# A change to a kernel

A Trainium2 kernel in Tile. Each change is traced through the code before it is run; then its result is given, and at the end why.

## The inputs

From the reference program:

~~~python
kernel_name = 'mk_perceiver_d4_seqx_r4_52ba4f'
~~~

The reference program's inputs, by name, type and shape:

~~~text
x: float32 [16, 64, 256]
ctx_1024: float32 [16, 1601, 256]
mask_BxSxS2_bk1: bool [16, 64, 1601]
mask_1xSxS2_ff0: float32 [1, 64, 1601]
L0_attn_wq: float32 [256, 64]
L0_attn_bq: float32 [64]
L0_attn_wqc: float32 [64, 128]
L0_attn_bqc: float32 [128]
L0_attn_wqr: float32 [256, 128]
L0_attn_bqr: float32 [128]
L0_attn_wkv: float32 [256, 64]
L0_attn_bkv: float32 [64]
L0_attn_wkr: float32 [256, 128]
L0_attn_bkr: float32 [128]
L0_attn_wkc: float32 [64, 128]
L0_attn_bkc: float32 [128]
L0_attn_wv: float32 [64, 256]
L0_attn_bv: float32 [256]
L0_attn_wo: float32 [256, 256]
L0_attn_bo: float32 [256]
L0_ffn_Wg: float32 [8, 256]
L0_ffn_W1: float32 [8, 682, 256]
L0_ffn_W2: float32 [8, 682, 256]
L0_ffn_W3: float32 [8, 256, 682]
L1_xattn_Wq: float32 [256, 512]
L1_xattn_Wk: float32 [256, 512]
L1_xattn_Wv: float32 [256, 512]
L1_xattn_Wo: float32 [512, 256]
L1_xattn_bo: float32 [256]
L1_attn_w_qkv: float32 [768, 256]
L1_attn_b_qkv: float32 [768]
L1_attn_w_out: float32 [256, 256]
L1_attn_b_out: float32 [256]
L1_ffn_w1: float32 [1024, 256]
L1_ffn_conv_w: float32 [1024, 1, 3]
L1_ffn_conv_b: float32 [1024]
L1_ffn_w2: float32 [256, 1024]
L2_xattn_kernel_q: float32 [1, 1, 256, 256]
L2_xattn_kernel_k: float32 [1, 1, 256, 256]
L2_xattn_kernel_v: float32 [1, 1, 256, 256]
L2_xattn_bias_q: float32 [256]
L2_xattn_bias_k: float32 [256]
L2_xattn_bias_v: float32 [256]
L2_attn_Wq: float32 [256, 256]
L2_attn_Wk: float32 [256, 256]
L2_attn_Wv: float32 [256, 256]
L2_attn_Wfc: float32 [256, 256]
L2_attn_bfc: float32 [256]
L2_attn_gamma: float32 [256]
L2_attn_beta: float32 [256]
L2_ffn_wg_red: float32 [16, 256]
L2_ffn_wg: float32 [8, 16]
L2_ffn_w1: float32 [8, 256, 1024]
L2_ffn_b1: float32 [8, 1024]
L2_ffn_w2: float32 [8, 1024, 256]
L2_ffn_b2: float32 [8, 256]
L3_attn_cpe1_w: float32 [256, 1, 3]
L3_attn_cpe1_b: float32 [256]
L3_attn_norm1_g: float32 [256]
L3_attn_norm1_b: float32 [256]
L3_attn_in_w: float32 [256, 256]
L3_attn_in_b: float32 [256]
L3_attn_actp_w: float32 [256, 256]
L3_attn_actp_b: float32 [256]
L3_attn_dwc_w: float32 [256, 1, 3]
L3_attn_dwc_b: float32 [256]
L3_attn_qk_w: float32 [256, 512]
L3_attn_qk_b: float32 [512]
L3_attn_lepe_w: float32 [256, 1, 3]
L3_attn_lepe_b: float32 [256]
L3_attn_out_w: float32 [256, 256]
L3_attn_out_b: float32 [256]
L3_attn_cpe2_w: float32 [256, 1, 3]
L3_attn_cpe2_b: float32 [256]
L3_attn_norm2_g: float32 [256]
L3_attn_norm2_b: float32 [256]
L3_attn_fc1_w: float32 [256, 1024]
L3_attn_fc1_b: float32 [1024]
L3_attn_fc2_w: float32 [1024, 256]
L3_attn_fc2_b: float32 [256]
L3_ffn_router_w: float32 [8, 256]
L3_ffn_w1: float32 [8, 256, 1024]
L3_ffn_w2: float32 [8, 1024, 256]
~~~

## The kernel

This version passes the check below. Parts that the changes do not touch are left out, as marked.

~~~python
import math
import numpy as np
import concourse.bass as bass
import concourse.tile as tile
# ... lines 5 to 10 stand in the diff
PSUM = bass.MemoryType.PSUM
P = 128
B, S, D = 16, 64, 256
NT = B * S // P
NTOK = B * S
S2 = 1601
NKT = 13
HALVES = ((0, 1024), (1024, S2 - 1024))
HID0 = 682
# ... lines 20 to 25 stand in the diff
    return min(P, S2 - kt * P)
def _hid0_rows(c):
    return min(P, HID0 - c * P)
def _constants():
    p = np.arange(P)
    cols, at = [], {}
    def put(name, a):
        a = np.asarray(a, np.float64).reshape(P, -1)
        n = sum(c.shape[1] for c in cols)
        at[name] = (n, a.shape[1])
        cols.append(a)
    same = (p[:, None] // S) == (p[None, :] // S)
    put("ident", np.eye(P))
    put("ones", np.ones((P, P)))
# ... lines 40 to 45 stand in the diff
    put("pow", np.broadcast_to(np.array([-0.5, 0.5]), (P, 2)))
    put("cadd", np.where(same & (p[None, :] <= p[:, None]), 0.0, -1.0e30))
    put("cmul", same & (p[:, None] <= p[None, :]))
    put("blk", ((p[:, None] // 16) == (p[None, :] // 16)) / S)
    f = 1.0 / 10000.0 ** (np.arange(0, P, 2) / P)
    ang = np.arange(S)[None, :] * np.concatenate([f, f])[:, None]
    put("cos0", np.cos(ang))
    put("sin0", np.sin(ang) * np.where(p < S, -1.0, 1.0)[:, None])
    th = 1.0 / 10000.0 ** (np.arange(P) / P)
    put("cos3", np.broadcast_to(np.cos(th), (P, P)))
    put("sin3", np.broadcast_to(np.sin(th), (P, P)))
    rot = np.zeros((2, P, P))
    for c in range(2):
        for i in range(S):
            t = th[c * S + i]
            rot[c, 2 * i, 2 * i] = np.cos(t)
            rot[c, 2 * i + 1, 2 * i] = -np.sin(t)
            rot[c, 2 * i, 2 * i + 1] = np.sin(t)
            rot[c, 2 * i + 1, 2 * i + 1] = np.cos(t)
    put("rot3", rot.transpose(1, 0, 2))
    return np.ascontiguousarray(np.concatenate(cols, 1).astype(np.float32)), at
_PVEC = [
# ... lines 68 to 74 stand in the diff
    ("L3_attn_norm2_g", 2), ("L3_attn_norm2_b", 2), ("L3_attn_fc1_b", 8),
]
_BVEC = [
    ("L0_attn_bv", 0), ("L0_attn_bo", 0), ("L1_xattn_bo", 0), ("L1_attn_b_qkv", 512),
    ("L1_attn_b_out", 0), ("L2_xattn_bias_v", 0), ("L2_attn_bfc", 0), ("L3_attn_qk_b", 256),
    ("L3_attn_fc2_b", 0),
]
def _layout(inp):
    a = {k: np.asarray(v) for k, v in inp.items()}
    def t(name, *axes):
        return np.ascontiguousarray(a[name].transpose(axes))
    out = {
        "x": np.ascontiguousarray(a["x"].reshape(NTOK, D)),
        "ctx": np.ascontiguousarray(a["ctx_1024"]),
# ... lines 89 to 97 stand in the diff
        "L1_woutT": t("L1_attn_w_out", 1, 0),
        "L1_w1T": t("L1_ffn_w1", 1, 0),
        "L1_w2T": t("L1_ffn_w2", 1, 0),
        "L2_wgredT": t("L2_ffn_wg_red", 1, 0),
        "L3_routerT": t("L3_ffn_router_w", 1, 0),
    }
    for n in ("q", "k", "v"):
        out[f"L2_k{n}"] = np.ascontiguousarray(a[f"L2_xattn_kernel_{n}"].reshape(D, D))
# ... lines 106 to 116 stand in the diff
        if v.ndim == 3:
            v = v.reshape(-1, P, 3).transpose(1, 0, 2).reshape(P, -1)
        elif v.size < P:
            v = np.concatenate([v, np.zeros(P - v.size, v.dtype)]).reshape(P, 1)
        else:
            v = v.reshape(-1, P).T
        assert v.shape == (P, n), (name, v.shape)
        pv.append(v)
    out["pvec"] = np.ascontiguousarray(np.concatenate(pv, 1))
    out["bvec"] = np.ascontiguousarray(np.concatenate([a[n][o : o + D] for n, o in _BVEC]))
    out["cst"] = _constants()[0]
    return out
class Net:
    def __init__(self, tc, io):
        self.tc, self.nc, self.io = tc, tc.nc, io
        self.flip = 0
        self.fixed = False
    def evac(self, out, in_):
        self.flip ^= 1
        if self.flip:
            self.nc.scalar.copy(out, in_)
        else:
            self.nc.vector.tensor_copy(out, in_)
    def pinned(self, ins):
        if self.fixed:
            self.tc.keep_in_program_order(ins)
    def mm(self, out, lhsT, rhs, start=True, stop=True):
        self.pinned(self.nc.tensor.matmul(out, lhsT, rhs, start=start, stop=stop))
    def tr(self, out, in_):
        n = in_.shape[0]
        self.pinned(self.nc.tensor.transpose(out, in_, self.ident[:n, :n]))
    def psum(self, pool, shape, tag):
        return pool.tile(shape, F32, tag=tag, name=tag)
    def c(self, name):
        o, n = self.cat[name]
        return self.cst[:, o : o + n]
    def pv(self, name):
        o, n = self.pat[name]
        return self.pvec[:, o : o + n]
    def bv(self, i):
        return self.bvec[:, i * D : (i + 1) * D]
    def load_constants(self, pool):
        nc, io = self.nc, self.io
        self.x = pool.tile([P, NT, D], F32, tag="x", name="x")
        nc.sync.dma_start(self.x, io["x"].rearrange("(t p) d -> p t d", p=P))
        self.cat = _constants()[1]
        self.cst = pool.tile([P, io["cst"].shape[1]], F32, tag="cst", name="cst")
        nc.scalar.dma_start(self.cst, io["cst"])
# ... lines 165 to 169 left out
        nc.scalar.dma_start(self.pvec, io["pvec"])
        self.bvec = pool.tile([P, len(_BVEC) * D], F32, tag="bvec", name="bvec")
        nc.scalar.dma_start(self.bvec, io["bvec"].partition_broadcast(P))
        self.gates = pool.tile([P, 2, 2 * E + 16], F32, tag="gates", name="gates")
        for o, n, name in ((0, E, "L0_WgT"), (E, E, "L3_routerT"), (2 * E, 16, "L2_wgredT")):
            nc.scalar.dma_start(
                self.gates[:, :, o : o + n], io[name].rearrange("(c p) n -> p c n", p=P)
            )
        self.b2 = pool.tile([E, D], F32, tag="b2", name="b2")
        nc.scalar.dma_start(self.b2, io["L2_ffn_b2"])
        self.wg2 = pool.tile([E, 16], F32, tag="wg2", name="wg2")
        nc.scalar.dma_start(self.wg2, io["L2_ffn_wg"])
        self.ident = self.c("ident")
    def slot(self, pool, tag, parts):
        n_cols = {"wst": 4096, "stream": 6530}[tag]
        t = pool.tile([P, n_cols], F32, tag=tag, name=tag)
        views, o = [], 0
        for src in parts:
            k, n = src.shape
            full, rest = divmod(k, P)
            nch = full + (rest > 0)
            v = t[:, o : o + nch * n].rearrange("p (c n) -> p c n", n=n)
            if full:
                self.nc.sync.dma_start(
                    v[:, :full, :], src[: full * P, :].rearrange("(c p) n -> p c n", p=P)
                )
            if rest:
                self.nc.sync.dma_start(v[:rest, full, :], src[full * P :, :])
            views.append(v)
            o += nch * n
        assert o <= n_cols
        return views
# ... lines 202 to 204 left out
    def weights(self, *names):
        return self.slot(self.wpool, "wst", [self.io[n] for n in names])
    def layernorm(self, small, src, out, eps=1e-5):
        nc = self.nc
        for h in range(2):
            mv = small.tile([P, 4, 2], F32, tag="mv", name="mv")
            for i in range(4):
                st = small.tile([P, 6], F32, tag="bst", name="bst")
                nc.vector.bn_stats(st, src[:, 4 * h + i, :])
                nc.vector.bn_aggr(mv[:, i, :], st)
            ve = small.tile([P, 4], F32, tag="ve", name="ve")
            nc.vector.tensor_scalar(ve, mv[:, :, 1], eps, None, ALU.add)
            rs = small.tile([P, 4], F32, tag="rs", name="rs")
            nc.gpsimd.tensor_tensor(rs, ve, self.c("pow")[:, 0:1].to_broadcast([P, 4]), ALU.pow)
            for i in range(4):
                nc.vector.tensor_scalar(
                    out[:, 4 * h + i, :], src[:, 4 * h + i, :], mv[:, i, 0:1], rs[:, i : i + 1],
                    ALU.subtract, ALU.mult,
                )
    def to_T(self, pp, tag, src, dst, g=None, b=None):
        for h in range(2):
            for kc in range(2):
                ps = self.psum(pp, [P, 512], tag)
                for i in range(4):
                    self.tr(ps[:, i * P : (i + 1) * P], src[:, 4 * h + i, kc * P : (kc + 1) * P])
                o = dst[:, kc, h * 512 : (h + 1) * 512]
                if g is None:
                    self.evac(o, ps)
                else:
                    self.nc.vector.tensor_scalar(
                        o, ps, g[:, kc : kc + 1], b[:, kc : kc + 1], ALU.mult, ALU.add
                    )
# ... lines 237 to 245 left out
    def norm_T(self, wk, small, pp, tag):
        xn = wk.tile([P, NT, D], F32, tag="xn", name="xn")
        self.layernorm(small, self.x, xn)
        xnT = wk.tile([P, 2, NTOK], F32, tag="xnT", name="xnT")
        self.to_T(pp, tag, xn, xnT)
        return xn, xnT
# ... lines 252 to 256 left out
    def project_T(self, ps, w, xT, cols, tok):
        n = w.shape[1]
        for kc in range(n):
            self.mm(ps, w[:, kc, cols], xT[:, kc, tok], kc == 0, kc == n - 1)
    def project_N(self, ps, xT, t, w, cols=slice(None)):
        n = w.shape[1]
        for kc in range(n):
            self.mm(ps, xT[:, kc, t * P : (t + 1) * P], w[:, kc, cols], kc == 0, kc == n - 1)
    def probs_T(self, sp, pst, Sx, bias, scale, total):
        nc = self.nc
        nc.scalar.activation(Sx, Sx, AF.Exp, bias=bias, scale=scale, accum_out=total)
# ... lines 268 to 279 left out
    def L0_xattn(self, _):
        nc, tc = self.nc, self.tc
        with (
            tc.tile_pool(name="l0x", bufs=1) as wk,
            tc.tile_pool(name="l0xm", bufs=4) as small,
        ):
            Q2 = wk.tile([P, 2, B, 2, S], F32, tag="Q2", name="Q2")
            with (
                tc.tile_pool(name="l0xn", bufs=1) as wn,
                tc.tile_pool(name="l0xn_t", bufs=4, space=PSUM) as pst,
            ):
                _, xnT = self.norm_T(wn, small, pst, "pst")
# ... lines 292 to 297 left out
            with (
# ... lines 299 to 301 left out
                tc.tile_pool(name="l0x_a", bufs=1, space=PSUM) as psa,
            ):
# ... lines 304 to 306 left out
                def prepare(b, kc):
                    if kc == 0:
# ... lines 309 to 314 left out
                        tot = small.tile([P, 8], F32, tag="tot", name="tot")
# ... lines 316 to 385 left out
                def finish(st):
                    b, kc, acc = st["b"], st["kc"], st["acc"]
# ... lines 388 to 405 left out
                def back(t):
                    aT, rec = pairs[t]
                    ps = self.psum(pst, [P, 16, 16], "pst")
                    flat = ps.rearrange("p h d -> p (h d)")
# ... lines 410 to 423 left out
                for u in [(b, kc) for b in range(B) for kc in range(2)] + [None, None]:
                    st = prepare(*u) if u is not None else None
                    for i in range(4):
# ... lines 427 to 446 left out
                        if wait:
                            expo(*wait.pop(0))
# ... lines 449 to 452 left out
    def L1_xattn(self, w):
# ... lines 454 to 456 left out
        G = 4
        with (
            tc.tile_pool(name="l1x", bufs=1) as wk,
            tc.tile_pool(name="l1xm", bufs=4) as small,
            tc.tile_pool(name="l1x_t", bufs=2, space=PSUM) as pst,
        ):
            qT = wk.tile([P, 4, NTOK], F32, tag="qT", name="qT")
            with tc.tile_pool(name="l1xn", bufs=1) as wn:
                _, xnT = self.norm_T(wn, small, pst, "pst")
# ... lines 466 to 472 left out
            with (
                tc.tile_pool(name="l1xs", bufs=2) as sp,
                tc.tile_pool(name="l1x_s", bufs=2, space=PSUM) as pss,
                tc.tile_pool(name="l1x_a", bufs=2, space=PSUM) as psa,
            ):
                for b in range(B):
# ... lines 479 to 496 left out
                    for j in range(4):
# ... lines 498 to 515 left out
                        tot = small.tile([P, 1], F32, tag="tot", name="tot")
                        PT = self.probs_T(sp, pst, Sx, nm, 1.0, tot)
                        acc = self.psum(psa, [P, D], "acc")
# ... lines 519 to 530 left out
                        po = self.psum(pst, [P, S], "pst")
# ... lines 532 to 547 left out
    def L2_xattn(self, w):
# ... lines 549 to 551 left out
        with (
            tc.tile_pool(name="l2x", bufs=1) as wk,
# ... lines 554 to 557 left out
            tc.tile_pool(name="l2x_o", bufs=2, space=PSUM) as pso,
        ):
            _, xnT = self.norm_T(wk, small, pst, "pst")
# ... lines 561 to 568 left out
            for b in range(B):
# ... lines 570 to 610 left out
                if b % 2 == 0:
                    po = self.psum(pso, [P, D], "pso")
# ... lines 613 to 621 left out
    def L3_xattn(self, _):
        nc, tc = self.nc, self.tc
        with (
            tc.tile_pool(name="l3x", bufs=1) as wk,
            tc.tile_pool(name="l3xs", bufs=2) as sp,
            tc.tile_pool(name="l3xm", bufs=4) as small,
        ):
            xnT = wk.tile([P, 2, NTOK], F32, tag="xnT", name="xnT")
            with (
                tc.tile_pool(name="l3xn", bufs=1) as wn,
                tc.tile_pool(name="l3xn_t", bufs=4, space=PSUM) as pst,
            ):
                xn = wn.tile([P, NT, D], F32, tag="xn", name="xn")
                self.layernorm(small, self.x, xn)
                self.to_T(pst, "pst", xn, xnT)
            with (
                tc.tile_pool(name="l3x_s", bufs=7, space=PSUM) as pss,
                tc.tile_pool(name="l3x_a", bufs=1, space=PSUM) as psa,
            ):
# ... lines 641 to 682 left out
                def finish(st):
                    b, kc, acc = st["b"], st["kc"], st["acc"]
# ... lines 685 to 717 left out
        ps = self.psum(pst, [P, 2, P], "pst")
        for kc in range(2):
# ... lines 720 to 722 left out
        py = self.psum(pst, [P, D], "pst")
        for kc in range(2):
# ... lines 725 to 731 left out
    def L0_attn(self, w):
        nc, tc = self.nc, self.tc
        wq, wkv, wqc, wkc, wqr, wkr, wv, wo = w
        H = 16
        with (
            tc.tile_pool(name="l0a", bufs=1) as wk,
# ... lines 738 to 740 left out
            tc.tile_pool(name="l0a_a", bufs=2, space=PSUM) as psa,
        ):
            _, xnT = self.norm_T(wk, small, pst, "pst")
# ... lines 744 to 779 left out
            for t in range(NT):
# ... lines 781 to 802 left out
                tot = small.tile([P, H], F32, tag="tot", name="tot")
# ... lines 804 to 806 left out
                acc = self.psum(psa, [P, H, 16], "acc")
# ... lines 808 to 830 left out
    def L1_attn(self, w):
        nc, tc = self.nc, self.tc
        wqkv, wout = w
        H = 16
        bqkv = self.pv("L1_attn_b_qkv")
        with (
            tc.tile_pool(name="l1a", bufs=1) as wk,
# ... lines 838 to 840 left out
            tc.tile_pool(name="l1a_a", bufs=2, space=PSUM) as psa,
        ):
            _, xnT = self.norm_T(wk, small, pst, "pst")
# ... lines 844 to 859 left out
            for t in range(NT):
                tok = slice(t * P, (t + 1) * P)
                acc = self.psum(psa, [P, H, 17], "acc")
# ... lines 863 to 888 left out
    def L2_attn(self, w):
        nc, tc = self.nc, self.tc
        Wq, Wk, Wv, Wfc = w
        with (
            tc.tile_pool(name="l2a", bufs=1) as wk,
            tc.tile_pool(name="l2as", bufs=2) as sp,
            tc.tile_pool(name="l2am", bufs=4) as small,
            tc.tile_pool(name="l2a_t", bufs=4, space=PSUM) as pst,
        ):
            _, xnT = self.norm_T(wk, small, pst, "pst")
            self.add_bias(6)
            qT = wk.tile([P, 2, NTOK], F32, tag="qT", name="qT")
            kT = wk.tile([P, 2, NTOK], F32, tag="kT", name="kT")
            for dst, wm in ((qT, Wq), (kT, Wk)):
                for c in range(2):
                    for h in range(2):
                        tok = slice(h * 512, (h + 1) * 512)
                        ps = self.psum(pst, [P, 512], "pst")
                        self.project_T(ps, wm, xnT, slice(c * P, (c + 1) * P), tok)
                        self.evac(dst[:, c, tok], ps)
            out = wk.tile([P, NT, D], F32, tag="out", name="out")
            for t in range(NT):
# ... lines 911 to 913 left out
                self.project_N(ps, xnT, t, Wv)
                self.evac(v, ps)
                ps = self.psum(pst, [P, P], "pst")
                for kc in range(2):
                    self.mm(ps, qT[:, kc, tok], kT[:, kc, tok], kc == 0, kc == 1)
# ... lines 919 to 923 left out
                nc.vector.tensor_reduce(nm, Sx, AX.X, ALU.max, negate=True)
                tot = small.tile([P, 1], F32, tag="tot", name="tot")
                nc.scalar.activation(Sx, Sx, AF.Exp, bias=nm, scale=1.0, accum_out=tot)
                rec = small.tile([P, 1], F32, tag="rec", name="rec")
                nc.vector.reciprocal(rec, tot)
                ps = self.psum(pst, [P, P], "pst")
                self.tr(ps, Sx)
                PT = sp.tile([P, P], F32, tag="PT", name="PT")
                self.evac(PT, ps)
                ps = self.psum(pst, [P, D], "pst")
                self.mm(ps, PT, v)
                nc.vector.scalar_tensor_tensor(out[:, t, :], ps, rec, v, ALU.mult, ALU.add)
            self.layernorm(small, out, out)
            oT = wk.tile([P, 2, NTOK], F32, tag="oT", name="oT")
            self.to_T(pst, "pst", out, oT, self.pv("L2_attn_gamma"), self.pv("L2_attn_beta"))
            for t in range(NT):
                ps = self.psum(pst, [P, D], "pst")
                self.project_N(ps, oT, t, Wfc)
                self.add_to_x(t, ps)
    def first_max(self, small, lg, tag):
        nc = self.nc
        shape = [P, NT, E]
        m = small.tile([P, NT, 1], F32, tag=f"m{tag}", name=f"m{tag}")
        nc.vector.tensor_reduce(m, lg, AX.X, ALU.max)
        oh = small.tile(shape, F32, tag=f"oh{tag}", name=f"oh{tag}")
        nc.vector.tensor_tensor(oh, lg, m.to_broadcast(shape), ALU.is_equal)
        nc.vector.scalar_tensor_tensor(
            oh, oh, -float(E), self.c("iota8").unsqueeze(1).to_broadcast(shape), ALU.mult, ALU.add
        )
        lo = small.tile([P, NT, 1], F32, tag=f"lo{tag}", name=f"lo{tag}")
        nc.vector.tensor_reduce(lo, oh, AX.X, ALU.min)
        nc.vector.tensor_tensor(oh, oh, lo.to_broadcast(shape), ALU.is_equal)
        return m, oh
    def top2(self, small, lg):
        nc = self.nc
        shape = [P, NT, E]
        m1, oh1 = self.first_max(small, lg, "a")
        lg2 = small.tile(shape, F32, tag="lg2", name="lg2")
        nc.vector.scalar_tensor_tensor(lg2, oh1, -BIG, lg, ALU.mult, ALU.add)
        m2, oh2 = self.first_max(small, lg2, "b")
        e2 = small.tile([P, NT, 1], F32, tag="e2", name="e2")
        nc.vector.tensor_tensor(e2, m2, m1, ALU.subtract)
        nc.scalar.activation(e2, e2, AF.Exp)
        g1 = small.tile([P, NT, 1], F32, tag="g1", name="g1")
        nc.vector.tensor_scalar(g1, e2, 1.0, None, ALU.add)
        nc.vector.reciprocal(g1, g1)
# ... lines 970 to 983 stand in the diff
            self.project_N(ps[:, t, :], xT, t, w)
# ... lines 985 to 1017 stand in the diff
            tc.tile_pool(name="l0f", bufs=1) as wk,
            tc.tile_pool(name="l0fs", bufs=2) as sp,
            tc.tile_pool(name="l0fm", bufs=1) as small,
            tc.tile_pool(name="l0fb", bufs=4) as stat,
            tc.tile_pool(name="l0f_t", bufs=2, space=PSUM) as pst,
# ... lines 1023 to 1059 stand in the diff
        with (
            tc.tile_pool(name="l2f", bufs=1) as wk,
            tc.tile_pool(name="l2fs", bufs=2) as sp,
# ... lines 1063 to 1072 stand in the diff
            nc.vector.tensor_reduce(nr, sq, AX.X, ALU.add)
            nc.gpsimd.tensor_tensor(nr, nr, self.c("pow")[:E, 1:2], ALU.pow)
            nc.vector.tensor_scalar(nr, nr, 1e-4, None, ALU.max)
            nc.vector.reciprocal(nr, nr)
            wu = small.tile([E, 16], F32, tag="wu", name="wu")
            nc.vector.tensor_scalar(wu, self.wg2, nr, None, ALU.mult)
            ps = self.psum(pst, [P, E], "pst")
            self.tr(ps[:16, :], wu)
            wuT = small.tile([16, 1, E], F32, tag="wuT", name="wuT")
            nc.vector.tensor_copy(wuT[:, 0, :], ps[:16, :])
            xr = small.tile([16, 1, NTOK], F32, tag="xr", name="xr")
            for h in range(2):
                tok = slice(h * 512, (h + 1) * 512)
                ps = self.psum(pst, [P, 512], "pst")
                self.project_T(ps[:16, :], self.gates[:, :, 2 * E : 2 * E + 16], xnT, slice(None), tok)
                nc.vector.tensor_copy(xr[:, 0, tok], ps[:16, :])
            lg = self.gate_logits(small, pst, xr, wuT)
            m, oh = self.first_max(small, lg, "a")
            nc.vector.tensor_tensor(lg, lg, m.to_broadcast(shape), ALU.subtract)
            nc.scalar.activation(lg, lg, AF.Exp)
# ... lines 1093 to 1098 stand in the diff
            for h in range(2):
                ps = self.psum(pst, [P, 512], "pst")
                for i in range(4):
                    self.tr(ps[:E, i * P : (i + 1) * P], gate[:, h * 4 + i, :])
                self.evac(gT[:, h * 512 : (h + 1) * 512], ps[:E, :])
            for t in range(NT):
# ... lines 1105 to 1111 stand in the diff
            tc.tile_pool(name="l3f", bufs=1) as wk,
            tc.tile_pool(name="l3fs", bufs=2) as sp,
# ... lines 1114 to 1144 stand in the diff
        n = wf.shape[1] * P
        a = small.tile([P, 1], F32, tag="wa", name="wa")
        nc.vector.tensor_reduce(a, wf, AX.X, ALU.add, apply_absolute_value=True)
        ps = self.psum(pst, [P, 1], "pst")
        self.mm(ps, self.c("ones"), a)
        m = small.tile([P, 1], F32, tag="wm", name="wm")
        nc.vector.tensor_scalar(m, ps, 1.0 / n, 1e-5, ALU.mult, ALU.max)
        s = small.tile([P, 1], F32, tag="ws", name="ws")
        nc.vector.reciprocal(s, m)
        nc.vector.tensor_scalar(wf, wf, s, MAGIC, ALU.mult, ALU.add)
        nc.vector.tensor_scalar(wf, wf, MAGIC, 1.0, ALU.subtract, ALU.min)
# ... lines 1156 to 1165 left out
    def load_L1_ffn(self):
        return self.weights("L1_w1T", "L1_w2T")
    def L1_ffn(self, w):
        nc, tc = self.nc, self.tc
        w1, w2 = w
        NH = 8
        cw, cb = self.pv("L1_ffn_conv_w"), self.pv("L1_ffn_conv_b")
        with (
            tc.tile_pool(name="l1f", bufs=1) as wk,
            tc.tile_pool(name="l1fs", bufs=2) as sp,
            tc.tile_pool(name="l1fm", bufs=1) as small,
            tc.tile_pool(name="l1fb", bufs=4) as stat,
            tc.tile_pool(name="l1f_t", bufs=4, space=PSUM) as pst,
            tc.tile_pool(name="l1f_o", bufs=2, space=PSUM) as pso,
        ):
            self.quant_weight(small, pst, w1)
            self.quant_weight(small, pst, w2)
            xn = wk.tile([P, NT, D], F32, tag="xn", name="xn")
            self.layernorm(stat, self.x, xn)
            am = small.tile([P, NT], F32, tag="am", name="am")
            nc.vector.tensor_reduce(am, xn, AX.X, ALU.max, apply_absolute_value=True)
            s, inv = self.token_scale(small, am, "x")
            for t in range(NT):
                xt = xn[:, t, :]
                nc.vector.tensor_scalar(xt, xt, s[:, t : t + 1], MAGIC, ALU.mult, ALU.add)
                nc.vector.tensor_scalar(xt, xt, MAGIC, 127.0, ALU.subtract, ALU.min)
                nc.vector.tensor_scalar(xt, xt, -128.0, inv[:, t : t + 1], ALU.max, ALU.mult)
            xT = wk.tile([P, 2, NTOK], F32, tag="xT", name="xT")
            self.to_T(pst, "pst", xn, xT)
            hT = wk.tile([P, NH, NTOK], F32, tag="hT", name="hT")
            for h in range(2):
                tok = slice(h * 512, (h + 1) * 512)
                for c in range(NH):
                    ps = self.psum(pst, [P, 8, S], "pst")
                    self.project_T(
                        ps.rearrange("p b s -> p (b s)"), w1, xT, slice(c * P, (c + 1) * P), tok
                    )
                    o = hT[:, c, tok].rearrange("p (b s) -> p b s", s=S)
# ... lines 1204 to 1211 left out
                    nc.scalar.activation(hT[:, c, tok], hT[:, c, tok], AF.Silu)
            am2 = small.tile([P, NT, 2], F32, tag="am2", name="am2")
            for t in range(NT):
                for g in range(2):
                    ps = self.psum(pst, [P, 512], "pst")
                    for i in range(4):
                        self.tr(ps[:, i * P : (i + 1) * P], hT[:, 4 * g + i, t * P : (t + 1) * P])
# ... lines 1219 to 1233 left out
            for h in range(2):
# ... lines 1235 to 1240 left out
                for i in range(4):
                    t = 4 * h + i
                    po = self.psum(pso, [P, D], "pso")
# ... lines 1244 to 1249 left out
        for kc in range(2):
# ... lines 1251 to 1262 left out
    def L3_attn(self, w):
        nc, tc = self.nc, self.tc
        in_w, actp_w, qk_w, out_w = w
        pv = lambda n: self.pv(f"L3_attn_{n}")
        NH = 8
        with (
            tc.tile_pool(name="l3a", bufs=1) as wk,
# ... lines 1270 to 1272 left out
            tc.tile_pool(name="l3a_o", bufs=2, space=PSUM) as pso,
        ):
# ... lines 1275 to 1298 left out
            xnT = T(3, "xnT")
# ... lines 1300 to 1346 left out
            for c in range(2):
                for t in range(NT):
                    self.mm(
# ... lines 1350 to 1353 left out
            for c in range(2):
                for h in range(2):
                    pn = self.psum(pst, [P, 512], "pst")
                    pd = self.psum(pso, [P, 512], "pso")
                    for i in range(8):
# ... lines 1359 to 1361 left out
                        cols = slice(c * P, (c + 1) * P)
                        pk = self.psum(pst, [P, P], "pst")
                        self.mm(pk, kr[r : r + S, t, cols], v[r : r + S, t, cols])
# ... lines 1365 to 1370 left out
                        self.mm(pn[:, i * S : (i + 1) * S], kv, qr[:, c, tok])
                        self.mm(pd[:, i * S : (i + 1) * S], km, qT[:, c, tok])
# ... lines 1373 to 1378 left out
            self.conv_T(lepe, xi, pv("lepe_w"), pv("lepe_b"))
# ... lines 1380 to 1382 left out
            each(out_w, att, lambda c, tok, ps: nc.vector.scalar_tensor_tensor(
                x2T[:, c, tok], ps, pv("out_b")[:, c : c + 1], x1T[:, c, tok], ALU.add, ALU.add))
            x3T = T(2, "x3T")
            self.conv_T(x3T, x2T, pv("cpe2_w"), pv("cpe2_b"))
# ... lines 1387 to 1390 left out
            self.layernorm(small, x3, n2)
            xn2T = T(7, "xn2T")
            self.to_T(pst, "pst", n2, xn2T, pv("norm2_g"), pv("norm2_b"))
# ... lines 1394 to 1396 left out
            for q in range(4):
                tok = slice(q * 256, (q + 1) * 256)
                hT = wk.tile([P, NH, 256], F32, tag=f"s{(1, 4)[q % 2]}", name="hT")
                for c in range(NH):
                    ps = self.psum(pst, [P, 256], "pst")
                    self.project_T(ps, FC1, xn2T, slice(c * P, (c + 1) * P), tok)
                    nc.scalar.activation(
                        hT[:, c, :], ps, AF.Gelu, bias=pv("fc1_b")[:, c : c + 1]
                    )
                for i in range(2):
                    po = self.psum(pso, [P, D], "pso")
                    self.project_N(po, hT, i, FC2)
                    self.add_to_x(2 * q + i, po)
    STAGES = (
        "L0_xattn", "L0_attn", "L0_ffn", "L1_xattn", "L1_attn", "L1_ffn", "L2_xattn", "L2_attn",
        "L2_ffn", "L3_xattn", "L3_attn", "L3_ffn",
    )
    def run(self, out, stages=STAGES):
# ... lines 1415 to 1420 stand in the diff
            self.load_constants(const)
            held = {}
            def load(n):
                if n is not None and n not in held:
                    f = getattr(self, f"load_{n}", None)
                    held[n] = f() if f else None
            for i, name in enumerate(stages):
                load(name)
                load(stages[i + 1] if i + 1 < len(stages) else None)
                getattr(self, name)(held.pop(name))
            for t in range(NT):
                self.nc.sync.dma_start(out[t * P : (t + 1) * P, :], self.x[:, t, :])
def build(nc, arrays, stages=Net.STAGES):
    io = {}
    for name, a in arrays.items():
        dt = U8 if a.dtype == bool else F32
        io[name] = nc.dram_tensor(f"in_{name}_dram", a.shape, dt, kind="ExternalInput").ap()
    out = nc.dram_tensor("out_0_dram", (NTOK, D), F32, kind="ExternalOutput").ap()
    with tile.TileContext(nc) as tc:
        Net(tc, io).run(out, stages)
def kernel(**inputs):
# ... lines 1442 to 1447 left out
    return r.results[0]["out_0_dram"].reshape(B, S, D)
~~~

## The check

Each version is built for the chip and then run in the instruction-level simulator with its race detector on. The run must end, and the outputs must be finite and agree with the reference within bounds. A version can fail by a data race, a semaphore race, a deadlock, NaN or inf, wrong values, a read of memory that it has not written, or a refusal by the build. The simulator fills memory that was never written with NaN and refuses most reads of bytes that still belong to an earlier tile. Tile gives a tile its slot at its first write; tiles of one tag take their slots in the order in which the code first writes them, while other ready work may be reordered; a deadlock over slots is found when the kernel is built. The race detector takes semaphore waits and drains, with what follows from them, as order. Queue order serves between TensorE's matmuls and transposes, except in the row-tile case below; on another engine it does not order a compute instruction's write after an earlier compute instruction's read, whatever the distance. It also counts as data races, when nothing orders them, two engines on one PSUM bank and 32-partition quadrant, reads included; two matmuls from different row tiles of one tiling mode into one bank and quadrant; and two Pool instructions in which different Q7 cores both read or both write the same 16 partitions, the cores being counted from each operand's start partition. A wait on an engine's compute instruction covers its earlier compute instructions. Most reads of SBUF or PSUM bytes last written under another tensor's name are refused, padding included.

## Change 1, to the kernel above

~~~diff
--- before.py
+++ after.py
@@ -5,6 +5,7 @@
 from concourse import mybir
 F32 = mybir.dt.float32
 U8 = mybir.dt.uint8
+U32 = mybir.dt.uint32
 AF = mybir.ActivationFunctionType
 ALU = mybir.AluOpType
 AX = mybir.AxisListType
@@ -20,6 +21,9 @@
 NC0 = 6
 E = 8
 CAP = max(1, int(1.25 * NTOK / E * 2))
+PW = 260
+SPARE = P
+HIDP = 768
 BIG = 3.0e38
 MAGIC = 12582912.0
 def _key_rows(kt):
@@ -40,6 +44,11 @@
     put("tri", p[:, None] <= p[None, :])
     put("hm8", (p[:, None] // 16) == np.arange(8)[None, :])
     put("hm2", 0.25 * (((p[:, None] // 16) % 2) == np.arange(2)[None, :]))
+    put("iota24", np.broadcast_to(np.arange(24), (P, 24)))
+    put("steps", np.broadcast_to(P * np.arange(8), (P, 8)))
+    put("below", np.broadcast_to(np.tril(np.ones((8, 8)), -1).reshape(-1), (P, 64)))
+    put("row", p[:, None])
+    put("tok", p[:, None] + P * np.arange(NT)[None, :])
     put("par", ((p[:, None] // 16) % 2) == np.arange(2)[None, :])
     put("half", (p[:, None] // S) == np.arange(2)[None, :])
     put("iota8", np.broadcast_to(np.arange(8), (P, 8)))
@@ -68,7 +77,7 @@
     ("L0_attn_bq", 1), ("L0_attn_bkv", 1), ("L0_attn_bqc", 1), ("L0_attn_bqr", 1),
     ("L0_attn_bkr", 1), ("L0_attn_bkc", 1), ("L1_attn_b_qkv", 6), ("L1_ffn_conv_w", 24),
     ("L1_ffn_conv_b", 8), ("L2_xattn_bias_q", 2), ("L2_xattn_bias_k", 2), ("L2_attn_gamma", 2),
-    ("L2_attn_beta", 2), ("L2_ffn_b1", 64), ("L3_attn_cpe1_w", 6), ("L3_attn_cpe1_b", 2),
+    ("L2_attn_beta", 2), ("L3_attn_cpe1_w", 6), ("L3_attn_cpe1_b", 2),
     ("L3_attn_norm1_g", 2), ("L3_attn_norm1_b", 2), ("L3_attn_in_b", 2), ("L3_attn_actp_b", 2),
     ("L3_attn_dwc_w", 6), ("L3_attn_dwc_b", 2), ("L3_attn_qk_b", 4), ("L3_attn_lepe_w", 6),
     ("L3_attn_lepe_b", 2), ("L3_attn_out_b", 2), ("L3_attn_cpe2_w", 6), ("L3_attn_cpe2_b", 2),
@@ -89,9 +98,6 @@
         "ctxT": t("ctx_1024", 0, 2, 1),
         "mask0": np.ascontiguousarray(a["mask_BxSxS2_bk1"]),
         "mask1T": np.ascontiguousarray(a["mask_1xSxS2_ff0"][0].T),
-        "L0_W1T": t("L0_ffn_W1", 0, 2, 1),
-        "L0_W2T": t("L0_ffn_W2", 0, 2, 1),
-        "L0_W3T": t("L0_ffn_W3", 0, 2, 1),
         "L0_WgT": t("L0_ffn_Wg", 1, 0),
         "L1_WkT": t("L1_xattn_Wk", 1, 0),
         "L1_wqkvT": t("L1_attn_w_qkv", 1, 0),
@@ -106,11 +112,24 @@
     for n in (
         "L0_attn_wq", "L0_attn_wqc", "L0_attn_wqr", "L0_attn_wkv", "L0_attn_wkr", "L0_attn_wkc",
         "L0_attn_wv", "L0_attn_wo", "L1_xattn_Wq", "L1_xattn_Wv", "L1_xattn_Wo", "L2_attn_Wq",
-        "L2_attn_Wk", "L2_attn_Wv", "L2_attn_Wfc", "L2_ffn_wg", "L2_ffn_w1", "L2_ffn_w2", "L2_ffn_b2",
+        "L2_attn_Wk", "L2_attn_Wv", "L2_attn_Wfc", "L2_ffn_wg", "L2_ffn_b2",
         "L3_attn_in_w", "L3_attn_actp_w", "L3_attn_qk_w", "L3_attn_out_w", "L3_attn_fc1_w",
-        "L3_attn_fc2_w", "L3_ffn_w1", "L3_ffn_w2",
+        "L3_attn_fc2_w",
     ):
         out[n] = np.ascontiguousarray(a[n])
+    def rows(*mats):
+        parts = [m.reshape(E, -1, P, m.shape[2]).transpose(0, 2, 1, 3).reshape(E * P, -1) for m in mats]
+        return np.ascontiguousarray(np.concatenate(parts, 1))
+    def fill(m, axis):
+        pad = [(0, 0)] * 3
+        pad[axis] = (0, HIDP - HID0)
+        return np.pad(m, pad)
+    out["L0_experts"] = rows(
+        fill(a["L0_ffn_W1"].transpose(0, 2, 1), 2), fill(a["L0_ffn_W2"].transpose(0, 2, 1), 2),
+        fill(a["L0_ffn_W3"].transpose(0, 2, 1), 1),
+    )
+    out["L2_experts"] = rows(a["L2_ffn_w1"], a["L2_ffn_w2"], a["L2_ffn_b1"].reshape(E, 8 * P, 1))
+    out["L3_experts"] = rows(a["L3_ffn_w1"], a["L3_ffn_w2"])
     pv = []
     for name, n in _PVEC:
         v = a[name]
@@ -970,14 +989,6 @@
         g2 = small.tile([P, NT, 1], F32, tag="g2", name="g2")
         nc.vector.tensor_tensor(g2, e2, g1, ALU.mult)
         return oh1, g1, oh2, g2
-    def mix(self, small, oh1, g1, oh2, g2):
-        nc = self.nc
-        shape = [P, NT, E]
-        gate = small.tile(shape, F32, tag="gate", name="gate")
-        nc.vector.tensor_tensor(gate, oh1, g1.to_broadcast(shape), ALU.mult)
-        nc.vector.tensor_tensor(oh2, oh2, g2.to_broadcast(shape), ALU.mult)
-        nc.vector.tensor_tensor(gate, gate, oh2, ALU.add)
-        return gate
     def gate_logits(self, small, pp, xT, w):
         ps = self.psum(pp, [P, NT, E], "pst")
         for t in range(NT):
@@ -985,33 +996,156 @@
         lg = small.tile([P, NT, E], F32, tag="lg", name="lg")
         self.nc.vector.tensor_copy(lg, ps)
         return lg
-    def weigh(self, acc, po, gate, t, e):
-        g, a = gate[:, t, e : e + 1], acc[:, t, :]
-        if e == 0:
-            self.nc.vector.tensor_scalar(a, po, g, None, ALU.mult)
-        else:
-            self.nc.vector.scalar_tensor_tensor(a, po, g, a, ALU.mult, ALU.add)
-        if e == E - 1:
-            self.nc.gpsimd.tensor_tensor(self.x[:, t, :], self.x[:, t, :], a, ALU.add)
-    def experts(self, wk, sp, psh, pso, xnT, gate, w1, w2, bias):
+    def places(self, small, pp, oh, K):
         nc = self.nc
-        NH = 8
-        acc = wk.tile([P, NT, D], F32, tag="acc", name="acc")
-        for e in range(E):
-            W1, W2 = self.slot(self.stream, "stream", (self.io[w1][e], self.io[w2][e]))
-            for h in range(2):
-                tok = slice(h * 512, (h + 1) * 512)
-                hT = sp.tile([P, NH, 512], F32, tag="hT", name="hT")
-                for c in range(NH):
-                    ps = self.psum(psh, [P, 512], "psh")
-                    self.project_T(ps, W1, xnT, slice(c * P, (c + 1) * P), tok)
-                    b = 0.0 if bias is None else bias[:, e * NH + c : e * NH + c + 1]
-                    nc.scalar.activation(hT[:, c, :], ps, AF.Gelu, bias=b)
-                for i in range(4):
-                    t = h * 4 + i
-                    po = self.psum(pso, [P, D], "pso")
-                    self.project_N(po, hT, i, W2)
-                    self.weigh(acc, po, gate, t, e)
+        G = K * NT
+        flat = oh.rearrange("p g e -> p (g e)")
+        ps = self.psum(pp, [P, G, E], "pst")
+        self.mm(ps.rearrange("p g e -> p (g e)"), self.c("ones"), flat)
+        cum = small.tile([P, G + 1, E], F32, tag="cum", name="cum")
+        nc.vector.memset(cum[:, 0, :], 0.0)
+        for g in range(G):
+            nc.vector.tensor_tensor(cum[:, g + 1, :], cum[:, g, :], ps[:, g, :], ALU.add)
+        ps = self.psum(pp, [P, G, E], "pst")
+        self.mm(ps.rearrange("p g e -> p (g e)"), self.c("tri"), flat)
+        place = small.tile([P, G, E], F32, tag="place", name="place")
+        nc.vector.tensor_tensor(place, ps, cum[:, :G, :], ALU.add)
+        return place, cum[:, NT, :], cum[:, G, :]
+    def slots(self, small, oh, place, count, K, tiles):
+        nc = self.nc
+        G = K * NT
+        full = small.tile([P, E, 8], F32, tag="full", name="full")
+        nc.vector.tensor_tensor(
+            full, count.unsqueeze(2).to_broadcast([P, E, 8]),
+            self.c("steps").unsqueeze(1).to_broadcast([P, E, 8]), ALU.is_gt,
+        )
+        num = small.tile([P, E], F32, tag="num", name="num")
+        nc.vector.tensor_reduce(num, full, AX.X, ALU.add)
+        before = full
+        nc.vector.tensor_tensor(
+            before, num.unsqueeze(1).to_broadcast([P, E, E]),
+            self.c("below").rearrange("p (a b) -> p a b", b=E), ALU.mult,
+        )
+        base = small.tile([P, E], F32, tag="base", name="base")
+        nc.vector.tensor_reduce(base, before, AX.X, ALU.add)
+        end = small.tile([P, E], F32, tag="end", name="end")
+        nc.vector.tensor_tensor(end, base, num, ALU.add)
+        past = small.tile([P, tiles, E], F32, tag="past", name="past")
+        nc.vector.tensor_tensor(
+            past, self.c("iota24")[:, :tiles].unsqueeze(2).to_broadcast([P, tiles, E]),
+            end.unsqueeze(1).to_broadcast([P, tiles, E]), ALU.is_ge,
+        )
+        who = small.tile([P, tiles], F32, tag="who", name="who")
+        nc.vector.tensor_reduce(who, past, AX.X, ALU.add)
+        nc.vector.tensor_scalar(who, who, float(E - 1), float(P), ALU.min, ALU.mult)
+        rows = small.tile([P, tiles], U32, tag="rows", name="rows")
+        nc.vector.tensor_scalar(rows, who, self.c("row"), None, ALU.add)
+        nc.vector.tensor_scalar(base, base, float(P), -1.0, ALU.mult, ALU.add)
+        at = place
+        nc.vector.tensor_tensor(at, place, base.unsqueeze(1).to_broadcast([P, G, E]), ALU.add)
+        nc.vector.tensor_tensor(at, at, oh, ALU.mult)
+        sf = small.tile([P, G], F32, tag="sf", name="sf")
+        nc.vector.tensor_reduce(sf, at, AX.X, ALU.add)
+        slot = small.tile([P, G], U32, tag="slot", name="slot")
+        nc.vector.tensor_copy(slot, sf)
+        return slot, rows
+    def empty_slots(self, small, name, tiles):
+        nc = self.nc
+        buf = self.dram.tile([tiles * P, PW], F32, tag=f"{name}i", name=f"{name}i")
+        none = small.tile([P, PW], F32, tag="none", name="none")
+        nc.gpsimd.memset(none, 0.0)
+        nc.vector.tensor_scalar(none[:, D + 1 : D + 2].bitcast(U32), self.c("row"), float(NTOK), None, ALU.add)
+        nc.sync.dma_start(
+            buf.rearrange("(i p) w -> p i w", p=P), none.unsqueeze(1).to_broadcast([P, tiles, PW])
+        )
+        return buf, none
+    def experts(self, name, empty, pays, slot, rows, weights, width, tiles, wk, sp, pst, pso, hidden, cols):
+        nc = self.nc
+        buf, none = empty
+        total = self.dram.tile([NTOK + SPARE, D], F32, tag=f"{name}o", name=f"{name}o")
+        nc.sync.dma_start(total[:NTOK, :].rearrange("(t p) d -> p t d", p=P), self.x)
+        nc.sync.dma_start(total[NTOK:, :], none[:, :D])
+        group = f"{name}s"
+        def fetch(i):
+            W = sp.tile([P, width], F32, tag="W", name="W", bufs=3)
+            nc.gpsimd.indirect_dma_start(
+                W, None, self.io[weights], bass.IndirectOffsetOnAxis(rows[:, i : i + 1], 0),
+                bounds_check=E * P - 1,
+            )
+            return W
+        ahead = [fetch(i) for i in range(2)]
+        for k, pay in enumerate(pays):
+            for t in range(NT):
+                g = k * NT + t
+                ins = nc.gpsimd.indirect_dma_start(
+                    buf, bass.IndirectOffsetOnAxis(slot[:, g : g + 1], 0), pay[:, t, :], None,
+                    bounds_check=tiles * P - 1,
+                )
+                self.tc.declare_no_dep(ins.ins, group=group, reason="other rows")
+                self.tc.add_to_no_dep_group(group, ins.ins)
+        for i in range(tiles):
+            W = ahead.pop(0)
+            if i + 2 < tiles:
+                ahead.append(fetch(i + 2))
+            xs = sp.tile([P, PW], F32, tag="xs", name="xs", bufs=3)
+            nc.sync.dma_start(xs, buf[i * P : (i + 1) * P, :])
+            ps = self.psum(pst, [P, 2, P], "pst")
+            for kc in range(2):
+                self.tr(ps[:, kc, :], xs[:, kc * P : (kc + 1) * P])
+            xT = sp.tile([P, 2, P], F32, tag="xT", name="xT")
+            self.evac(xT, ps)
+            hT = hidden(W, xT)
+            n = hT.shape[1]
+            W2 = W[:, cols : cols + n * D].rearrange("p (c n) -> p c n", n=D)
+            po = self.psum(pso, [P, D], "pso")
+            for c in range(n):
+                self.mm(po, hT[:, c, :], W2[:, c, :], c == 0, c == n - 1)
+            y = sp.tile([P, D], F32, tag="y", name="y")
+            nc.vector.tensor_scalar(y, po, xs[:, D : D + 1], None, ALU.mult)
+            nc.gpsimd.indirect_dma_start(
+                total, bass.IndirectOffsetOnAxis(xs[:, D + 1 : D + 2].bitcast(U32), 0), y, None,
+                bounds_check=NTOK + SPARE - 1, compute_op=ALU.add,
+            )
+        nc.sync.dma_start(self.x, total[:NTOK, :].rearrange("(t p) d -> p t d", p=P))
+    def payload(self, wk, small, stat, pst, name):
+        pay = wk.tile([P, NT, PW], F32, tag="pay", name="pay")
+        xn = pay[:, :, 0:D]
+        self.layernorm(stat, self.x, xn)
+        xnT = wk.tile([P, 2, NTOK], F32, tag="xnT", name="xnT")
+        self.to_T(pst, "pst", xn, xnT)
+        self.label(pay)
+        return pay, xnT
+    def label(self, pay):
+        self.nc.vector.tensor_copy(pay[:, :, D + 1].bitcast(U32), self.c("tok"))
+        self.nc.gpsimd.memset(pay[:, :, D + 2 :], 0.0)
+    def two_choices(self, wk, small, pst, name, pay, oh1, g1, oh2, g2, cap=None):
+        nc = self.nc
+        oh = small.tile([P, 2 * NT, E], F32, tag="oh", name="oh")
+        nc.vector.tensor_copy(oh[:, :NT, :], oh1)
+        nc.vector.tensor_copy(oh[:, NT:, :], oh2)
+        place, one, count = self.places(small, pst, oh, 2)
+        pay2 = wk.tile([P, NT, PW], F32, tag="pay2", name="pay2")
+        nc.scalar.copy(pay2[:, :, :D], pay[:, :, :D])
+        self.label(pay2)
+        for k, (p, g) in enumerate(((pay, g1), (pay2, g2))):
+            if cap is None:
+                nc.vector.tensor_copy(p[:, :, D : D + 1], g)
+            else:
+                pl = place[:, k * NT : (k + 1) * NT, :]
+                own = small.tile([P, NT, E], F32, tag="own", name="own")
+                if k:
+                    nc.vector.tensor_tensor(
+                        own, pl, one.unsqueeze(1).to_broadcast([P, NT, E]), ALU.subtract
+                    )
+                    pl = own
+                nc.vector.scalar_tensor_tensor(
+                    own, pl, float(cap), oh[:, k * NT : (k + 1) * NT, :], ALU.is_le, ALU.mult
+                )
+                kept = small.tile([P, NT, 1], F32, tag="kept", name="kept")
+                nc.vector.tensor_reduce(kept, own, AX.X, ALU.add)
+                nc.vector.tensor_tensor(p[:, :, D : D + 1], g, kept, ALU.mult)
+        slot, rows = self.slots(small, oh, place, count, 2, 23)
+        return (pay, pay2), slot, rows
     def L0_ffn(self, _):
         nc, tc = self.nc, self.tc
         with (
@@ -1023,37 +1157,29 @@
             tc.tile_pool(name="l0f_h", bufs=2, space=PSUM) as psh,
             tc.tile_pool(name="l0f_o", bufs=2, space=PSUM) as pso,
         ):
-            _, xnT = self.norm_T(wk, stat, pst, "pst")
+            empty = self.empty_slots(small, "l0", 23)
+            pay, xnT = self.payload(wk, small, stat, pst, "l0")
             lg = self.gate_logits(small, pst, xnT, self.gates[:, :, 0:E])
-            gate = self.mix(small, *self.top2(small, lg))
-            acc = wk.tile([P, NT, D], F32, tag="acc", name="acc")
-            for e in range(E):
-                W1, W2, W3 = self.slot(
-                    self.stream, "stream", [self.io[n][e] for n in ("L0_W1T", "L0_W2T", "L0_W3T")]
-                )
-                for h in range(2):
-                    tok = slice(h * 512, (h + 1) * 512)
-                    hT = sp.tile([P, NC0, 512], F32, tag="hT", name="hT")
-                    for c in range(NC0):
-                        m = _hid0_rows(c)
-                        p1 = self.psum(psh, [P, 512], "p1")
-                        p2 = self.psum(psh, [P, 512], "p2")
-                        cols = slice(c * P, c * P + m)
-                        self.project_T(p1[:m, :], W1, xnT, cols, tok)
-                        self.project_T(p2[:m, :], W2, xnT, cols, tok)
-                        s = sp.tile([P, 512], F32, tag="s", name="s")
-                        nc.scalar.activation(s[:m, :], p1[:m, :], AF.Silu)
-                        nc.vector.tensor_tensor(hT[:m, c, :], p2[:m, :], s[:m, :], ALU.mult)
-                    for i in range(4):
-                        t = h * 4 + i
-                        po = self.psum(pso, [P, D], "pso")
-                        for c in range(NC0):
-                            m = _hid0_rows(c)
-                            self.mm(
-                                po, hT[:m, c, i * P : (i + 1) * P], W3[:m, c, :],
-                                c == 0, c == NC0 - 1,
-                            )
-                        self.weigh(acc, po, gate, t, e)
+            pays, slot, rows = self.two_choices(wk, small, pst, "l0", pay, *self.top2(small, lg))
+            def hidden(W, xT):
+                W1 = W[:, : 2 * HIDP].rearrange("p (c n) -> p c n", n=HIDP)
+                W2 = W[:, 2 * HIDP : 4 * HIDP].rearrange("p (c n) -> p c n", n=HIDP)
+                hT = sp.tile([P, NC0, P], F32, tag="hT", name="hT")
+                for g in range(0, NC0, 3):
+                    p1 = self.psum(psh, [P, 3, P], "p1")
+                    p2 = self.psum(psh, [P, 3, P], "p2")
+                    for w, ps in ((W1, p1), (W2, p2)):
+                        for c in range(3):
+                            cols = slice((g + c) * P, (g + c + 1) * P)
+                            self.project_T(ps[:, c, :], w, xT, cols, slice(None))
+                    s = sp.tile([P, 3, P], F32, tag="s", name="s", bufs=1)
+                    nc.scalar.activation(s, p1, AF.Silu)
+                    nc.vector.tensor_tensor(hT[:, g : g + 3, :], p2, s, ALU.mult)
+                return hT
+            self.experts(
+                "l0", empty, pays, slot, rows, "L0_experts", 4 * HIDP + NC0 * D, 23, wk, sp, pst, pso,
+                hidden, 4 * HIDP,
+            )
     def L2_ffn(self, _):
         nc, tc = self.nc, self.tc
         shape = [P, NT, E]
@@ -1063,10 +1189,11 @@
             tc.tile_pool(name="l2fm", bufs=1) as small,
             tc.tile_pool(name="l2fb", bufs=4) as stat,
             tc.tile_pool(name="l2f_t", bufs=2, space=PSUM) as pst,
-            tc.tile_pool(name="l2f_h", bufs=4, space=PSUM) as psh,
+            tc.tile_pool(name="l2f_h", bufs=3, space=PSUM) as psh,
             tc.tile_pool(name="l2f_o", bufs=2, space=PSUM) as pso,
         ):
-            _, xnT = self.norm_T(wk, stat, pst, "pst")
+            empty = self.empty_slots(small, "l2", 15)
+            pay, xnT = self.payload(wk, small, stat, pst, "l2")
             sq = small.tile([E, 16], F32, tag="sq", name="sq")
             nc.vector.tensor_tensor(sq, self.wg2, self.wg2, ALU.mult)
             nr = small.tile([E, 1], F32, tag="nr", name="nr")
@@ -1093,6 +1220,9 @@
             score = small.tile([P, NT, 1], F32, tag="score", name="score")
             nc.vector.tensor_reduce(score, lg, AX.X, ALU.add)
             nc.vector.reciprocal(score, score)
+            nc.vector.tensor_copy(pay[:, :, D : D + 1], score)
+            place, _one, count = self.places(small, pst, oh, 1)
+            slot, rows = self.slots(small, oh, place, count, 1, 15)
             gate = small.tile(shape, F32, tag="gate", name="gate")
             nc.vector.tensor_tensor(gate, oh, score.to_broadcast(shape), ALU.mult)
             gT = small.tile([E, NTOK], F32, tag="gT", name="gT")
@@ -1105,7 +1235,28 @@
                 ps = self.psum(pst, [P, D], "pst")
                 self.mm(ps, gT[:, t * P : (t + 1) * P], self.b2)
                 self.add_to_x(t, ps)
-            self.experts(wk, sp, psh, pso, xnT, gate, "L2_ffn_w1", "L2_ffn_w2", self.pv("L2_ffn_b1"))
+            self.experts(
+                "l2", empty, (pay,), slot, rows, "L2_experts", 4104, 15, wk, sp, pst, pso,
+                self.gelu_hidden(sp, psh, 4096), 2048,
+            )
+    def gelu_hidden(self, sp, psh, bias=None):
+        nc = self.nc
+        def hidden(W, xT):
+            W1 = W[:, :2048].rearrange("p (c n) -> p c n", n=1024)
+            hT = sp.tile([P, 8, P], F32, tag="hT", name="hT")
+            for g in range(0, 8, 4):
+                ps = self.psum(psh, [P, 4, P], "psh")
+                for c in range(4):
+                    cols = slice((g + c) * P, (g + c + 1) * P)
+                    self.project_T(ps[:, c, :], W1, xT, cols, slice(None))
+                if bias is None:
+                    nc.scalar.activation(hT[:, g : g + 4, :], ps, AF.Gelu)
+                else:
+                    for c in range(4):
+                        b = W[:, bias + g + c : bias + g + c + 1]
+                        nc.scalar.activation(hT[:, g + c, :], ps[:, c, :], AF.Gelu, bias=b)
+            return hT
+        return hidden
     def L3_ffn(self, _):
         nc, tc = self.nc, self.tc
         with (
@@ -1114,31 +1265,19 @@
             tc.tile_pool(name="l3fm", bufs=1) as small,
             tc.tile_pool(name="l3fb", bufs=4) as stat,
             tc.tile_pool(name="l3f_t", bufs=2, space=PSUM) as pst,
-            tc.tile_pool(name="l3f_h", bufs=4, space=PSUM) as psh,
+            tc.tile_pool(name="l3f_h", bufs=3, space=PSUM) as psh,
             tc.tile_pool(name="l3f_o", bufs=2, space=PSUM) as pso,
         ):
-            _, xnT = self.norm_T(wk, stat, pst, "pst")
+            empty = self.empty_slots(small, "l3", 23)
+            pay, xnT = self.payload(wk, small, stat, pst, "l3")
             lg = self.gate_logits(small, pst, xnT, self.gates[:, :, E : 2 * E])
-            oh1, g1, oh2, g2 = self.top2(small, lg)
-            for k, oh in enumerate((oh1, oh2)):
-                flat = oh.rearrange("p t e -> p (t e)")
-                cum = small.tile([P, NT, E], F32, tag=f"cum{k}", name=f"cum{k}")
-                ps = self.psum(pst, [P, NT * E], "pst")
-                self.mm(ps, self.c("ones"), flat)
-                tot = small.tile([P, NT, E], F32, tag=f"tot{k}", name=f"tot{k}")
-                nc.vector.tensor_copy(tot.rearrange("p t e -> p (t e)"), ps)
-                nc.vector.memset(cum[:, 0, :], 0.0)
-                for t in range(1, NT):
-                    nc.vector.tensor_tensor(
-                        cum[:, t, :], cum[:, t - 1, :], tot[:, t - 1, :], ALU.add
-                    )
-                ps = self.psum(pst, [P, NT * E], "pst")
-                self.mm(ps, self.c("tri"), flat)
-                cf = cum.rearrange("p t e -> p (t e)")
-                nc.vector.tensor_tensor(cf, ps, cf, ALU.add)
-                nc.vector.scalar_tensor_tensor(oh, cum, float(CAP), oh, ALU.is_le, ALU.mult)
-            gate = self.mix(small, oh1, g1, oh2, g2)
-            self.experts(wk, sp, psh, pso, xnT, gate, "L3_ffn_w1", "L3_ffn_w2", None)
+            pays, slot, rows = self.two_choices(
+                wk, small, pst, "l3", pay, *self.top2(small, lg), cap=CAP
+            )
+            self.experts(
+                "l3", empty, pays, slot, rows, "L3_experts", 4096, 23, wk, sp, pst, pso,
+                self.gelu_hidden(sp, psh), 2048,
+            )
     def quant_weight(self, small, pst, w):
         nc = self.nc
         wf = w.rearrange("p c n -> p (c n)")
@@ -1415,6 +1554,7 @@
         tc = self.tc
         with (
             tc.tile_pool(name="const", bufs=1) as const,
+            tc.tile_pool(name="dram", bufs=1, space=bass.MemoryType.DRAM) as self.dram,
             tc.tile_pool(name="wst", bufs=2) as self.wpool,
             tc.tile_pool(name="stream", bufs=2) as self.stream,
         ):
~~~

### Trace

1. Hunks in order.
- `U32`, `PW = 260`, `SPARE = 128`, `HIDP = 768` are new.
- Constants `iota24`, `steps`, `below`, `row`, `tok` add 24+8+64+1+8 = 105 columns to `cst`; `L2_ffn_b1` (64) leaves `pvec`.
- `_layout` drops the per-expert arrays and packs `L0_experts`, `L2_experts`, `L3_experts` as `[E*P, width]`.
- `mix`, `weigh` and the dense `experts` go; `places`, `slots`, `empty_slots`, a sparse `experts`, `payload`, `label`, `two_choices` and `gelu_hidden` come.
- The FFN stages of L0, L2 and L3 are rewritten; `psh` falls from 4 to 3 bufs in L2 and L3.
- `run` opens a DRAM pool `self.dram`.

2. Packed widths. `rows` turns `[E, c*P, n]` into row `e*P+p`, column block `c`.
- L0: W1 2·768 and W2 2·768 make 3072, W3 6·256 = 1536, together 4608 = `4 * HIDP + NC0 * D`; `cols` 3072 is where W3 starts.
- L2: 2048+2048+8 = 4104, with the bias at 4096.
- L3: 4096.
- Padded hidden units: W1, W2 and W3 are zero from 682 to 767, so silu(0)·0 = 0 meets zero rows. All agree.

3. Ranks. With `tri[p,q] = p<=q`, the matmul gives an inclusive rank in the token tile, and `cum[:, g, :]` adds the earlier tiles. `cum[:, 0, :]` is memset and g = 0..15 write 1..16, so `cum[:, NT, :]` holds first-choice counts and `cum[:, G, :]` all counts. The old cap counted each choice apart; for k=1 the new code subtracts `one`, which is the same rank. Does `slots` destroy `place` before the cap reads it? `at = place` is overwritten in `slots`, called after both cap passes. Order is right.

4. Slots, by hand: count 130 exceeds steps 0 and 128, so `num` = 2. `before = full` is overwritten after `num` was reduced. `below` is strictly lower triangular, so `base[a]` sums `num[b]`, b<a. With base 2, rank 1 goes to 1+256-1 = 256, the first row of tile 2. Rank 130 goes to 385, inside tile 3. Tiles needed: 2048 assignments fill at most 16+7 = 23; L2's 1024 at most 8+7 = 15. Both equal the constants. For tile i, `who` counts ends ≤ i and is clipped to 7, so an unused tile fetches expert 7, rows 896..1023, within `E * P - 1`.

5. Is every byte of `buf` and `xs` written? `none` is memset, its column 257 becomes row+1024 as U32, and the broadcast DMA fills all `tiles*P` rows of 260. `pay` gets 0..255 from layernorm, 256 from the gate or score, 257 from `label`, 258..259 from the memset; `pay2` likewise, by `nc.scalar.copy`. `total` gets 1024 rows from `x` and 128 from `none[:, :D]`. An empty slot gives zero inputs, a finite `po`, weight 0 and a write to a spare row. No NaN source is found.

6. Can an accumulating scatter name one row twice? The Trainium skill's DMA page says duplicate indices in one indirect DMA lose addends. A tile belongs to one expert, and a token's two choices are different experts, so token rows are unique; empty slots use 1024+p, unique by partition. Across tiles, row 1024+p repeats, and so may a token. The same page says an accumulate beside another access needs the earlier semaphore. Each scatter writes `total` with no exemption, so Tile's write-after-write tracking puts that wait in. The final `dma_start(self.x, total...)` reads after them.

7. Exempted accesses: `declare_no_dep(ins.ins, group=group, ...)` covers the 16 (32 bytes-disjoint calls with two choices) payload scatters. Count corrected: L2 issues 8, L0 and L3 issue 16 each. Do any two touch the same DRAM rows? Step 4 maps (expert, rank) one-to-one, and dropped tokens keep their slot because `places` uses uncapped one-hots. So rows are disjoint. The group holds only scatters; the filler DMA and the `xs` loads are outside it, so their waits remain. How the builder records a group is not printed; the names give pairwise exemption within it.

8. Rings. `W` has 3 slots: W0, W1 are fetched ahead, W2 at i=0, W3 at i=1. W3 needs W0, last read by the i=0 matmuls issued earlier, which depend on no later Pool work. At i=20, W22 takes W19's slot; i=21 and 22 fetch nothing. `xs` has 3 and is released by its scatter. No cycle appears.

9. PSUM. L0: pst 2 + p1 2 + p2 2 + pso 2 = 8 banks. L2 and L3: 2+3+2 = 7. `[P,4,P]` is 2048 bytes, one bank. Sequential groups in a bank each finish before the next group's start flag, so clearing bits there loses no live partial sum.

10. SBUF peak, L0, bytes per partition with 32-byte padding.
- const: 8192 + cst 1537·4 → 6176 + pvec 110·4 → 448 + bvec 9216 + 256 + 1024 + 64 = 25376.
- wst 32768; stream 2·26144 = 52288.
- sp: W 55296, xs 3168, xT 2048, hT 6144, s 1536, y 2048 = 70240.
- wk: pay 8320, pay2 8320, xnT 8192 = 24832.
- small: none 1056, top2 set 1248, slot set 2976, own and kept 288 = 5568.
- stat: four tags of 32, times 4 = 512.

The sum is 211584. The SBUF page of the Trainium skill gives about 208 KiB usable, 212992; 1408 bytes remain. Lines 165 to 169 are left out, where the `pvec` tile must be made; it is counted.

11. Operands. `y` multiplies PSUM `po` by a `[P,1]` SBUF scalar, and `hT` takes `p2` from PSUM with `s` from SBUF: one PSUM tensor each. Pool touches only SBUF and DRAM. Accumulating and indirect DMAs are issued from GpSimd, as the Trainium skill requires for accumulation. U32 outputs hold small exact integers, and `bitcast` keeps 4 bytes.

12. L2 order. `add_to_x` with `b2` precedes `experts`, whose first line copies `self.x` into `total`, so the bias survives. `score` reaches `pay` before the scatter.

13. Weighing: the riskiest new access is the unordered payload scatter; the one-to-one slot map and `reason="other rows"` close it as far as printed lines go. The second risk is the 1408-byte margin. No certain fault was found, so the forecast is a pass.

Verdict before the run: it passes the check (chance of passing: 75 in 100).

### Result

The version passed the check. It also gave the right result on a Trainium2 chip.

## Why change 1 passed

A near version was refused by the build:

~~~text
ValueError: Not enough space for pool "l0fm" with 6.40625 kb per partition, max_allocated=0 in MemoryType.SB. There was 4.65625 kb per partition left
  Pool allocated at kernel.py:1155
  line 1587, in kernel: build(nc, arrays)
  line 1581, in build: Net(tc, io).run(out, stages)
  line 1557, in run: tc.tile_pool(name="const", bufs=1) as const,
~~~

From that version to this one (the hunks that bear on the fault; 7 others are left out):

~~~diff
--- before.py
+++ after.py
@@ -1003,10 +1003,8 @@
         ps = self.psum(pp, [P, G, E], "pst")
         self.mm(ps.rearrange("p g e -> p (g e)"), self.c("ones"), flat)
-        tot = small.tile([P, G, E], F32, tag="tot", name="tot")
-        nc.vector.tensor_copy(tot, ps)
         cum = small.tile([P, G + 1, E], F32, tag="cum", name="cum")
         nc.vector.memset(cum[:, 0, :], 0.0)
         for g in range(G):
-            nc.vector.tensor_tensor(cum[:, g + 1, :], cum[:, g, :], tot[:, g, :], ALU.add)
+            nc.vector.tensor_tensor(cum[:, g + 1, :], cum[:, g, :], ps[:, g, :], ALU.add)
         ps = self.psum(pp, [P, G, E], "pst")
         self.mm(ps.rearrange("p g e -> p (g e)"), self.c("tri"), flat)
@@ -1024,5 +1022,5 @@
         num = small.tile([P, E], F32, tag="num", name="num")
         nc.vector.tensor_reduce(num, full, AX.X, ALU.add)
-        before = small.tile([P, E, E], F32, tag="before", name="before")
+        before = full
         nc.vector.tensor_tensor(
             before, num.unsqueeze(1).to_broadcast([P, E, E]),
@@ -1044,5 +1042,5 @@
         nc.vector.tensor_scalar(rows, who, self.c("row"), None, ALU.add)
         nc.vector.tensor_scalar(base, base, float(P), -1.0, ALU.mult, ALU.add)
-        at = small.tile([P, G, E], F32, tag="at", name="at")
+        at = place
         nc.vector.tensor_tensor(at, place, base.unsqueeze(1).to_broadcast([P, G, E]), ALU.add)
         nc.vector.tensor_tensor(at, at, oh, ALU.mult)
@@ -1061,12 +1059,11 @@
             buf.rearrange("(i p) w -> p i w", p=P), none.unsqueeze(1).to_broadcast([P, tiles, PW])
         )
-        return buf
-    def experts(self, name, buf, pays, slot, rows, weights, width, tiles, wk, sp, pst, pso, hidden, cols):
+        return buf, none
+    def experts(self, name, empty, pays, slot, rows, weights, width, tiles, wk, sp, pst, pso, hidden, cols):
         nc = self.nc
+        buf, none = empty
         total = self.dram.tile([NTOK + SPARE, D], F32, tag=f"{name}o", name=f"{name}o")
-        first = nc.sync.dma_start(total[:NTOK, :].rearrange("(t p) d -> p t d", p=P), self.x)
-        zero = sp.tile([P, D], F32, tag="zero", name="zero", bufs=1)
-        nc.gpsimd.memset(zero, 0.0)
-        nc.sync.dma_start(total[NTOK:, :], zero)
+        nc.sync.dma_start(total[:NTOK, :].rearrange("(t p) d -> p t d", p=P), self.x)
+        nc.sync.dma_start(total[NTOK:, :], none[:, :D])
         group = f"{name}s"
         def fetch(i):
@@ -1147,4 +1145,5 @@
                 nc.vector.tensor_reduce(kept, own, AX.X, ALU.add)
                 nc.vector.tensor_tensor(p[:, :, D : D + 1], g, kept, ALU.mult)
+        slot, rows = self.slots(small, oh, place, count, 2, 23)
         return (pay, pay2), slot, rows
     def L0_ffn(self, _):
@@ -1174,10 +1173,10 @@
                             cols = slice((g + c) * P, (g + c + 1) * P)
                             self.project_T(ps[:, c, :], w, xT, cols, slice(None))
-                    s = sp.tile([P, 3, P], F32, tag="s", name="s")
+                    s = sp.tile([P, 3, P], F32, tag="s", name="s", bufs=1)
                     nc.scalar.activation(s, p1, AF.Silu)
                     nc.vector.tensor_tensor(hT[:, g : g + 3, :], p2, s, ALU.mult)
                 return hT
             self.experts(
-                "l0", buf, pays, slot, rows, "L0_experts", 4 * HIDP + NC0 * D, 23, wk, sp, pst, pso,
+                "l0", empty, pays, slot, rows, "L0_experts", 4 * HIDP + NC0 * D, 23, wk, sp, pst, pso,
                 hidden, 4 * HIDP,
             )
~~~

The change is most easily broken by SBUF space in L0. The near version shows it: pool `l0fm` needed 6.40625 kb (6560 bytes) with 4.65625 kb (4768) left, 1792 short.

Counted with 32-byte padding, the passing `l0fm` needs 5280 bytes. The near one adds `tot` 512, `before` 256 and `at` 512, which makes exactly 6560. In `sp`, opened earlier, the near version also held `zero` (1024) and a second slot of `s` (1536). Removing these 2560 leaves 7328 bytes. After 5280 for `l0fm` and 512 for `l0fb`, 1536 remain. The rule, that a pool must fit in what is left, comes from the message.

The savings rest on reuse that must stay ordered. `before = full` is overwritten only after `num` is reduced from `full`. `at = place` destroys the ranks, so `slot, rows = self.slots(small, oh, place, count, 2, 23)` now follows the cap loop that reads `place`. `cum` adds straight from `ps`, and the spare rows of `total` are cleared from `none[:, :D]`, which is zero because only column `D + 1` is rewritten.

The exempted scatters hit distinct rows, since base plus rank is unique over all pairs of expert and rank. The accumulating scatters carry no exemption.

The trace in hindsight. Step 10 decided it, with step 3 on the reuse of `place` and step 4 on `full`. Step 10 is false in "own and kept 288 = 5568": L0 passes no `cap`, so `own` and `kept` are not made there and `small` is 5280. Its sum of 211584 becomes 211296. Taking 212992 as the limit, the message implies 160 bytes more that no printed line accounts for, so 211456 are used and 1536 remain, not "1408", a figure that step 13 repeats. The pass settles the space doubt and, for the simulated inputs, the exempted scatters, whose builder behaviour step 7 took from the names. Step 10 rested on left-out lines for the `pvec` tile.

To carry over. When a change fits a nearly full SBUF by dropping tiles and reusing others, total the pools for each stage's actual branch in padded bytes, and check that every read of a reused tile comes before its overwrite.
